# Weight preparation moved out of the activation slots into the second image buffer, split per tap set across engines, with a two-block identity and re-cut start-up semaphores

A Trainium2 kernel in raw Bass, reviewed for correctness before it was run.

## The reference

~~~python
import numpy as np
import jax
import jax.numpy as jnp
def _softmax(x, axis=-1):
    return jax.nn.softmax(x, axis=axis)
def _gelu(x):
    return jax.nn.gelu(x, approximate=True)
def _silu(x):
    return jax.nn.silu(x)
def _sigmoid(x):
    return jax.nn.sigmoid(x)
def _layernorm(x, axis=-1, eps=1e-5):
    m = jnp.mean(x, axis=axis, keepdims=True)
    v = jnp.var(x, axis=axis, keepdims=True)
    return (x - m) / jnp.sqrt(v + eps)
def _scatter_add(tgt, idx, src, axis=0):
    return tgt.at[idx].add(src)
def _segment_sum(src, seg, n):
    return jax.ops.segment_sum(src, seg, n)
kernel_name = 'mk_conv_preact_d1_conv_nchw64_01a86f'
def setup_inputs(seed: int = 0):
    np.random.seed(seed)
    _w = jnp.asarray
    def _rec_inputs():
        import jax
        import jax.numpy as jnp
        _gk = jax.random.key(seed)
        x = -0.000125 + 0.9999 * jax.random.normal(jax.random.fold_in(_gk, 1), (2048, 64, 16, 16), jnp.float32)
        return x
    x = _rec_inputs()
    def _L0_conv_setup():
        import jax
        import jax.numpy as jnp
        import numpy as np
        DST_R = np.array([1, 1, 2, 3, 4, 4, 6, 7, 8, 10, 11, 12, 14, 14, 15, 16, 17, 17, 16, 15, 14, 14, 12, 10, 8, 6, 4, 4, 3, 2])
        DST_C = np.array([3, 5, 7, 9, 10, 11, 13, 13, 14, 15, 15, 16, 15, 16, 15, 14, 13, 11, 9, 7, 6, 5, 3, 2, 1, 0, 0, 1, 1, 2])
        SRC_R = np.array([13, 13, 14, 15, 16, 16, 6, 7, 8, 10, 11, 12, 2, 2, 3, 4, 5, 5, 4, 3, 2, 2, 12, 10, 8, 6, 16, 16, 15, 14])
        SRC_C = np.array([15, 5, 7, 9, 10, 11, 1, 1, 2, 3, 3, 4, 3, 4, 3, 2, 1, 11, 9, 7, 6, 5, 15, 14, 13, 12, 12, 13, 13, 14])
        _UP = np.zeros((4, 4), np.float32)
        _UP[[0, 0, 1, 2, 2], [0, 1, 1, 1, 2]] = 1
        _LEFT = np.zeros((4, 4), np.float32)
        _LEFT[[1, 2, 2, 2, 3], [1, 0, 1, 2, 1]] = 1
        _RIGHT = np.zeros((4, 4), np.float32)
        _RIGHT[[1, 2, 2, 2, 3], [1, 1, 2, 3, 3]] = 1
        def _out_mask():
            m = np.ones((16, 16), np.float32)
            for i in range(9):
                m[i, 7 + i:16] = 0
            for i in range(7):
                m[9 + i, 0:i + 1] = 0
            m[0, 4:7] = 0
            m[1, 6:8] = 0
            m[2, 8] = 0
            m[3, 9] = 0
            m[6, 12] = 0
            m[7, 13] = 0
            m[8, 14] = 0
            m[9, 14] = 0
            m[10, 14] = 0
            m[11, 15] = 0
            m[13:, 14:] = 0
            m[15, 13] = 0
            m[15, 7:9] = 0
            m[13, 5] = 0
            m[14, 6] = 0
            m[8, 0] = 0
            m[9, 1] = 0
            m[7, 0] = 0
            m[3, 0] = 0
            m[0:3, 0:2] = 0
            m[0, 2] = 0
            return m
        OUT_MASK = _out_mask()
        def _conv(x, w, b):
            y = jax.lax.conv_general_dilated(x, w, window_strides=(2, 2), padding='VALID', dimension_numbers=('NCHW', 'OIHW', 'NCHW'))
            return y + b[None, :, None, None]
        key = jax.random.key(seed)
        ks = jax.random.split(key, 7)
        B, C, O = (2048, 64, 64)
        x = jax.random.normal(ks[0], (B, C, 16, 16), dtype=jnp.float32)
        w_up = jax.random.normal(ks[1], (O, C, 4, 4), dtype=jnp.float32) * 0.05
        b_up = jax.random.normal(ks[2], (O,), dtype=jnp.float32) * 0.05
        w_left = jax.random.normal(ks[3], (O, C, 4, 4), dtype=jnp.float32) * 0.05
        b_left = jax.random.normal(ks[4], (O,), dtype=jnp.float32) * 0.05
        w_right = jax.random.normal(ks[5], (O, C, 4, 4), dtype=jnp.float32) * 0.05
        b_right = jax.random.normal(ks[6], (O,), dtype=jnp.float32) * 0.05
        return {'x': x, 'w_up': w_up, 'b_up': b_up, 'w_left': w_left, 'b_left': b_left, 'w_right': w_right, 'b_right': b_right}
    _L0_conv_all = _L0_conv_setup()
    _L0_conv_in = {k: v for k, v in _L0_conv_all.items() if k in ('w_up', 'b_up', 'w_left', 'b_left', 'w_right', 'b_right', )}
    del _L0_conv_all
    return {
        "x": x,
        "L0_conv_w_up": _L0_conv_in["w_up"],
        "L0_conv_b_up": _L0_conv_in["b_up"],
        "L0_conv_w_left": _L0_conv_in["w_left"],
        "L0_conv_b_left": _L0_conv_in["b_left"],
        "L0_conv_w_right": _L0_conv_in["w_right"],
        "L0_conv_b_right": _L0_conv_in["b_right"],
    }
def reference(x, L0_conv_w_up, L0_conv_b_up, L0_conv_w_left, L0_conv_b_left, L0_conv_w_right, L0_conv_b_right):
    import jax
    import jax.numpy as jnp
    def _L0_conv_ref(x, w_up, b_up, w_left, b_left, w_right, b_right):
        import jax
        import jax.numpy as jnp
        import numpy as np
        DST_R = np.array([1, 1, 2, 3, 4, 4, 6, 7, 8, 10, 11, 12, 14, 14, 15, 16, 17, 17, 16, 15, 14, 14, 12, 10, 8, 6, 4, 4, 3, 2])
        DST_C = np.array([3, 5, 7, 9, 10, 11, 13, 13, 14, 15, 15, 16, 15, 16, 15, 14, 13, 11, 9, 7, 6, 5, 3, 2, 1, 0, 0, 1, 1, 2])
        SRC_R = np.array([13, 13, 14, 15, 16, 16, 6, 7, 8, 10, 11, 12, 2, 2, 3, 4, 5, 5, 4, 3, 2, 2, 12, 10, 8, 6, 16, 16, 15, 14])
        SRC_C = np.array([15, 5, 7, 9, 10, 11, 1, 1, 2, 3, 3, 4, 3, 4, 3, 2, 1, 11, 9, 7, 6, 5, 15, 14, 13, 12, 12, 13, 13, 14])
        _UP = np.zeros((4, 4), np.float32)
        _UP[[0, 0, 1, 2, 2], [0, 1, 1, 1, 2]] = 1
        _LEFT = np.zeros((4, 4), np.float32)
        _LEFT[[1, 2, 2, 2, 3], [1, 0, 1, 2, 1]] = 1
        _RIGHT = np.zeros((4, 4), np.float32)
        _RIGHT[[1, 2, 2, 2, 3], [1, 1, 2, 3, 3]] = 1
        def _out_mask():
            m = np.ones((16, 16), np.float32)
            for i in range(9):
                m[i, 7 + i:16] = 0
            for i in range(7):
                m[9 + i, 0:i + 1] = 0
            m[0, 4:7] = 0
            m[1, 6:8] = 0
            m[2, 8] = 0
            m[3, 9] = 0
            m[6, 12] = 0
            m[7, 13] = 0
            m[8, 14] = 0
            m[9, 14] = 0
            m[10, 14] = 0
            m[11, 15] = 0
            m[13:, 14:] = 0
            m[15, 13] = 0
            m[15, 7:9] = 0
            m[13, 5] = 0
            m[14, 6] = 0
            m[8, 0] = 0
            m[9, 1] = 0
            m[7, 0] = 0
            m[3, 0] = 0
            m[0:3, 0:2] = 0
            m[0, 2] = 0
            return m
        OUT_MASK = _out_mask()
        def _conv(x, w, b):
            y = jax.lax.conv_general_dilated(x, w, window_strides=(2, 2), padding='VALID', dimension_numbers=('NCHW', 'OIHW', 'NCHW'))
            return y + b[None, :, None, None]
        xp = jnp.pad(x, ((0, 0), (0, 0), (1, 1), (1, 1)))
        xp = xp.at[:, :, DST_R, DST_C].set(xp[:, :, SRC_R, SRC_C])
        up = _conv(xp, w_up * jnp.asarray(_UP), b_up)
        left = _conv(xp, w_left * jnp.asarray(_LEFT), b_left)
        right = _conv(xp, w_right * jnp.asarray(_RIGHT), b_right)
        B, O = (up.shape[0], up.shape[1])
        out = jnp.zeros((B, O, 16, 16), x.dtype)
        out = out.at[:, :, 0::2, 0::2].set(up)
        out = out.at[:, :, 1::2, 0::2].set(left)
        out = out.at[:, :, 1::2, 1::2].set(right)
        return out * jnp.asarray(OUT_MASK)
    def _gn(v, G=32, eps=1e-5):
        B_, C_, H_, W_ = v.shape
        g = v.reshape(B_, G, C_ // G, H_, W_)
        m = jnp.mean(g, axis=(2, 3, 4), keepdims=True)
        s = jnp.var(g, axis=(2, 3, 4), keepdims=True)
        return ((g - m) / jnp.sqrt(s + eps)).reshape(v.shape)
    def _ln_c(v, eps=1e-6):
        m = jnp.mean(v, axis=1, keepdims=True)
        s = jnp.var(v, axis=1, keepdims=True)
        return (v - m) / jnp.sqrt(s + eps)
    def _ln_t(v, eps=1e-5):
        m = jnp.mean(v, axis=-1, keepdims=True)
        s = jnp.var(v, axis=-1, keepdims=True)
        return (v - m) / jnp.sqrt(s + eps)
    def _to_tokens(v):
        B_, C_, H_, W_ = v.shape
        return v.reshape(B_, C_, H_ * W_).transpose(0, 2, 1)
    def _from_tokens(t, like):
        B_, C_, H_, W_ = like.shape
        return t.transpose(0, 2, 1).reshape(B_, C_, H_, W_)
    x = x + _L0_conv_ref(_gn(x), L0_conv_w_up, L0_conv_b_up, L0_conv_w_left, L0_conv_b_left, L0_conv_w_right, L0_conv_b_right)
    return x
_drawn_inputs = setup_inputs
def setup_inputs(seed=0):
    import zlib
    import numpy as np
    out = dict(_drawn_inputs(seed))
    spreads = {}
    factors = {'L0_conv_b_up': 3.672, 'L0_conv_b_left': 3.646, 'L0_conv_b_right': 3.064}
    for name, (base, spread) in spreads.items():
        noise = np.random.default_rng([zlib.crc32(name.encode()), seed]).standard_normal(out[name].shape)
        drawn = base * np.exp(spread * noise) if base else spread * noise
        out[name] = jnp.asarray(drawn.astype(out[name].dtype))
    for name, factor in factors.items():
        out[name] = (out[name] * factor).astype(out[name].dtype)
    return out
~~~

## The kernel before

This version passed the check below.

~~~python
from contextlib import ExitStack
import concourse.bass as bass
import numpy as np
from concourse import mybir
F32 = mybir.dt.float32
F16 = mybir.dt.float16
ALU = mybir.AluOpType
ACT = mybir.ActivationFunctionType
AX = mybir.AxisListType
P = 128
B, C, HW = 2048, 64, 16
PIX = HW * HW
G = 16
NCHUNK = B // (2 * G)
SLOTS = 8
LAG = 2
GD = 8
GD0 = 9
EPS = 1e-5
GROUP = 2 * PIX
TP = 18
T_PAIR = 17 * TP
def t_at(r, c):
    return TP * (r - 1) + c
UP, LEFT, RIGHT = range(3)
TAPS = [
    [(0, 0), (0, 1), (1, 1), (2, 1), (2, 2)],
    [(1, 1), (2, 0), (2, 1), (2, 2), (3, 1)],
    [(1, 1), (2, 1), (2, 2), (2, 3), (3, 3)],
]
OUT_AT = [(0, 0), (1, 0), (1, 1)]
NT = 5
NTAP = 3 * NT
BANKS = [
    [(UP, 2, 0, 3, 2, 1, 6), (UP, 3, 0, 2, 2, 1, 6)],
    [(LEFT, 2, 0, 2, 2, 1, 6), (LEFT, 3, 1, 2, 2, 1, 6), (LEFT, 1, 1, 2, 5, 2, 4)],
    [(RIGHT, 3, 0, 2, 2, 1, 6), (RIGHT, 2, 0, 1, 2, 1, 6), (RIGHT, 1, 0, 2, 5, 3, 4)],
    [(RIGHT, 4, 1, 1, 2, 1, 7), (RIGHT, 0, 1, 2, 7, 3, 2), (UP, 1, 1, 2, 6, 3, 3), (LEFT, 0, 1, 2, 7, 4, 2)],
]
CROSSED = (False, True, False, True)
NB = len(BANKS)
BANK_COLS = [sum(r[3] * r[6] for r in rects) * G for rects in BANKS]
BANK_AT = [sum(BANK_COLS[:j]) for j in range(NB)]
QUARTER = G // 4
WRAPS = [
    (t_at(1, 3), t_at(13, 15), [(13 * TP + 13, -11 * TP - 11, 2), (TP - 1, TP - 1, 4)]),
    (t_at(1, 5), t_at(13, 5), [(13 * TP, -11 * TP, 2), (TP + 2, TP + 2, 4)]),
    (t_at(6, 0), t_at(6, 12), [(13, -11, 2), (2 * TP + 1, 2 * TP + 1, 4)]),
    (t_at(4, 1), t_at(16, 13), [(10 * TP + 5, -14 * TP - 7, 2), (9, -3, 2)]),
    (t_at(7, 13), t_at(7, 1), [(4 * TP + 2, 4 * TP + 2, 2)]),
]
PREP_BANKS = 8
STAT_OPS = 9
def view(tensor, at, dims, first=0, parts=P):
    full = tensor[:, ]
    row = full.ap[0][0]
    return bass.AP(full.tensor, full.offset + first * row + at, [[row, parts]] + [list(d) for d in dims])
def hex_conv(nc, x, w_up, b_up, w_left, b_left, w_right, b_right, out):
    ctx = ExitStack()
    with ctx:
        def sb(name, shape, dt):
            return ctx.enter_context(nc.sbuf_tensor(name, shape, dt))
        def sem(name):
            return ctx.enter_context(nc.semaphore(name))
        x_dram = x.rearrange("(n g h) c r q -> n (h c) g (r q)", g=G, h=2)
        out_dram = out.rearrange("(n g h) c r q -> n (h c) g (r q)", g=G, h=2)
        xs = sb("xs", [P, SLOTS, G * PIX], F32)
        tn = [sb(f"tn{b}", [P, G * T_PAIR], F32) for b in range(2)]
        wts = sb("wts", [P, NTAP, C], F32)
        res = sb("res", [P, sum(BANK_COLS)], F32)
        ident = sb("ident", [C, C], F32)
        blank = sb("blank", [P, P], F16)
        bias = sb("bias", [P, 3], F32)
        stats = sb("stats", [P, 2, G, 3], F32)
        mate = sb("mate", [P, G, 3], F32)
        gap = sb("gap", [P, G], F32)
        gap2 = sb("gap2", [P, G], F32)
        msum = sb("msum", [P, G], F32)
        m2 = sb("m2", [P, G], F32)
        var = sb("var", [P, G], F32)
        std = sb("std", [P, G], F32)
        warm = sb("warm", [C, 1], F32)
        small = sb("small", [P, 3, G], F32)
        rstd = sb("rstd", [P, G], F32)
        nmr = sb("nmr", [P, G], F32)
        psum = [ctx.enter_context(nc.psum_tensor(f"bank{j}", [P, 512], F32)) for j in range(2 * NB)]
        raw = xs[0:C, SLOTS - 1, 0:3 * C * 16]
        raw_v = raw.rearrange("p (t c k) -> p t c k", t=3, k=16)
        used = xs[0:C, SLOTS - 2, 0:(NTAP + 2) * C]
        used_v = used.rearrange("p (n c) -> p n c", c=C)
        loaded = [sem(f"loaded{s}") for s in range(SLOTS)]
        stored = [sem(f"stored{s}") for s in range(SLOTS)]
        w_loaded = sem("w_loaded")
        b_loaded = sem("b_loaded")
        quarter = [sem(f"quarter{n}") for n in range(3)]
        cleared = sem("cleared")
        taps_used = sem("taps_used")
        bn_done = sem("bn_done")
        stat_step = sem("stat_step")
        var_ready = sem("var_ready")
        std_ready = sem("std_ready")
        norm_ready = sem("norm_ready")
        t_dve = sem("t_dve")
        t_act = sem("t_act")
        t_ready = sem("t_ready")
        turned = sem("turned")
        bank_full = [sem(f"bank_full{j}") for j in range(NB)]
        bank_empty = sem("bank_empty")
        bank_added = sem("bank_added")
        def t_image(b, g):
            return view(tn[b], g * T_PAIR + t_at(1, 1), [(TP, HW), (1, HW)])
        def wait_t_free(engine, k):
            if k < 2:
                engine.wait_ge(cleared, 2)
            else:
                for j in (2, 3):
                    engine.wait_ge(bank_full[j], 2 * (k - 1))
        def x_image(s, g):
            return xs[:, s, g * PIX:(g + 1) * PIX].rearrange("p (r q) -> p r q", q=HW)
        block = ctx.enter_context(nc.Block())
        @block.sync
        def _(sp):
            def load(k):
                s = k % SLOTS
                sp.dma_start(xs[:, s, :].rearrange("p (g q) -> p g q", g=G), x_dram[k]).then_inc(loaded[s], 16)
            def store(k):
                s = k % SLOTS
                sp.wait_ge(bank_added, NB * (k + 1))
                sp.dma_start(out_dram[k], xs[:, s, :].rearrange("p (g q) -> p g q", g=G)).then_inc(stored[s], 16)
            for n in range(4):
                pairs = slice(QUARTER * n, QUARTER * (n + 1))
                sp.dma_start(xs[:, 0, :].rearrange("p (g q) -> p g q", g=G)[:, pairs],
                             x_dram[0][:, pairs]).then_inc(quarter[n] if n < 3 else loaded[0], 16)
            for t, w in enumerate((w_up, w_left, w_right)):
                sp.dma_start(raw[:, t * C * 16:(t + 1) * C * 16],
                             w.rearrange("o c a b -> o (c a b)")).then_inc(w_loaded, 16)
            load(1)
            load(2)
            for t, b in enumerate((b_up, b_left, b_right)):
                for h in range(2):
                    sp.dma_start(bias[C * h:C * h + C, t:t + 1],
                                 b.rearrange("(o a) -> o a", a=1)).then_inc(b_loaded, 16)
            for k in range(3, SLOTS - 2):
                load(k)
            sp.wait_ge(bank_empty, PREP_BANKS)
            load(SLOTS - 2)
            for k in range(NCHUNK - 1):
                store(k)
                if k == 0:
                    load(SLOTS - 1)
                elif k + SLOTS - 1 < NCHUNK:
                    sp.wait_ge(stored[(k - 1) % SLOTS], 16 * ((k - 1) // SLOTS + 1))
                    load(k + SLOTS - 1)
            for half in range(2):
                pairs = slice(G // 2 * half, G // 2 * (half + 1))
                sp.wait_ge(bank_added, NB * (NCHUNK + half))
                sp.dma_start(out_dram[NCHUNK - 1][:, pairs],
                             xs[:, SLOTS - 1, :].rearrange("p (g q) -> p g q", g=G)[:, pairs]
                             ).then_inc(stored[SLOTS - 1], 16)
            for s in range(SLOTS):
                sp.wait_ge(stored[s], 16 * (NCHUNK // SLOTS + (s == SLOTS - 1)))
        @block.vector
        def _(dve):
            def bn(k, u0, u1):
                if k >= NCHUNK:
                    return
                s = k % SLOTS
                if u0 == 0 and k:
                    dve.wait_ge(loaded[s], 16 * (k // SLOTS + 1))
                for u in range(u0, u1):
                    both = view(xs, (s * G + 2 * u) * PIX, [(1, PIX), (PIX, 2)])
                    last = nc.vector.bn_stats(stats[:, k % 2, 2 * u:2 * u + 2].rearrange("p g a -> p (g a)"), both)
                if u1 == G // 2:
                    last.then_inc(bn_done, 1)
            def moments(k, ahead):
                done = STAT_OPS * k
                own = stats[:, k % 2]
                nc.vector.stream_shuffle(mate[:].rearrange("p g a -> p (g a)"), own.rearrange("p g a -> p (g a)"),
                                         [p ^ 1 for p in range(32)]).then_inc(stat_step, 1)
                bn(ahead, 0, 1)
                dve.wait_ge(stat_step, done + 1)
                nc.vector.tensor_tensor(gap[:], own[:, :, 1], mate[:, :, 1], ALU.subtract).then_inc(stat_step, 1)
                nc.vector.tensor_tensor(m2[:], own[:, :, 2], mate[:, :, 2], ALU.add).then_inc(stat_step, 1)
                nc.vector.tensor_tensor(msum[:], own[:, :, 1], mate[:, :, 1], ALU.add).then_inc(stat_step, 1)
                dve.wait_ge(stat_step, done + 2)
                nc.vector.scalar_tensor_tensor(gap2[:], gap[:], float(PIX // 2), gap[:],
                                               op0=ALU.mult, op1=ALU.mult).then_inc(stat_step, 1)
                bn(ahead, 1, 2)
                dve.wait_ge(stat_step, done + 5)
                nc.vector.scalar_tensor_tensor(var[:], gap2[:], EPS * GROUP, m2[:],
                                               op0=ALU.add, op1=ALU.add).then_inc(var_ready, 1)
                bn(ahead, 2, 4)
            def norms(k, ahead):
                done = STAT_OPS * k + 5
                dve.wait_ge(std_ready, k + 1)
                nc.vector.reciprocal(small[:, 0], std[:]).then_inc(stat_step, 1)
                bn(ahead, 4, 5)
                dve.wait_ge(stat_step, done + 1)
                nc.vector.scalar_tensor_tensor(small[:, 1], var[:], -0.5 / GROUP, small[:, 0],
                                               op0=ALU.mult, op1=ALU.mult).then_inc(stat_step, 1)
                bn(ahead, 5, 6)
                dve.wait_ge(stat_step, done + 2)
                nc.vector.tensor_tensor(small[:, 2], small[:, 1], small[:, 0], ALU.mult).then_inc(stat_step, 1)
                bn(ahead, 6, 7)
                dve.wait_ge(stat_step, done + 3)
                nc.vector.scalar_tensor_tensor(rstd[:], small[:, 2], 1.5, small[:, 0],
                                               op0=ALU.add, op1=ALU.mult).then_inc(stat_step, 1)
                bn(ahead, 7, 8)
                dve.wait_ge(stat_step, done + 4)
                nc.vector.scalar_tensor_tensor(nmr[:], msum[:], -0.5, rstd[:],
                                               op0=ALU.mult, op1=ALU.mult).then_inc(norm_ready, 1)
            def t_pairs(b, s, g0, g1):
                for g in range(g0, g1):
                    last = nc.vector.tensor_scalar(t_image(b, g), x_image(s, g), rstd[:, g:g + 1], nmr[:, g:g + 1],
                                                   ALU.mult, ALU.add)
                return last
            def normalise(k, pairs=GD):
                dve.wait_ge(norm_ready, k + 1)
                wait_t_free(dve, k)
                t_pairs(k % 2, k % SLOTS, 0, pairs).then_inc(t_dve, 1)
            for n in range(4):
                if n < 3:
                    dve.wait_ge(quarter[n], 16)
                else:
                    dve.wait_ge(loaded[0], 16)
                bn(0, QUARTER // 2 * n, QUARTER // 2 * (n + 1))
            dve.wait_ge(bn_done, 1)
            moments(0, NCHUNK)
            norms(0, NCHUNK)
            normalise(0, GD0)
            bn(1, 0, G // 2)
            dve.wait_ge(bn_done, 2)
            for k in range(1, NCHUNK):
                moments(k, k + 1)
                norms(k, k + 1)
                normalise(k)
                if k + 1 < NCHUNK:
                    dve.wait_ge(bn_done, k + 2)
        @block.scalar
        def _(act):
            def root(k):
                act.wait_ge(var_ready, k + 1)
                nc.scalar.activation(std[:], var[:], ACT.Sqrt, scale=1.0 / GROUP).then_inc(std_ready, 1)
            def normalise(k, g0):
                act.wait_ge(norm_ready, k + 1)
                wait_t_free(act, k)
                for g in range(g0, G):
                    last = nc.scalar.activation(t_image(k % 2, g), x_image(k % SLOTS, g), ACT.Identity,
                                                bias=nmr[:, g:g + 1], scale=rstd[:, g:g + 1])
                last.then_inc(t_act, 1)
            def unload_weights(j):
                act.wait_ge(turned, j + 1)
                for h in range(2):
                    rows = slice(C * h, C * h + C)
                    m0, m1 = (1 if h + j == 0 else 0), min(2, NTAP + 1 - h - 2 * j)
                    n0 = 2 * j - 1 + h
                    last = nc.scalar.copy(wts[rows, n0 + m0:n0 + m1],
                                psum[j][rows, 0:2 * C].rearrange("p (n o) -> p n o", n=2)[:, m0:m1])
                last.then_inc(bank_empty, 1)
            def evacuate(k, b, j, pairs=G):
                act.wait_ge(bank_full[j], 2 * (k + 1))
                if k:
                    act.wait_ge(bank_added, NB * (k - 1) + j + 1)
                at = 0
                for n, rect in enumerate(BANKS[j]):
                    if n and rect[0] == BANKS[j][n - 1][0]:
                        continue
                    cols = sum(q[3] * q[6] * pairs for q in BANKS[j][n:] if q[0] == rect[0])
                    for to, frm in (((0, C), (C, 0)) if CROSSED[j] else ((None, None),)):
                        onto = slice(0, P) if to is None else slice(to, to + C)
                        banks = slice(0, P) if to is None else slice(frm, frm + C)
                        last = nc.scalar.activation(res[onto, BANK_AT[j] + at:BANK_AT[j] + at + cols],
                                                    psum[NB * b + j][banks, at:at + cols], ACT.Identity,
                                                    bias=bias[onto, rect[0]:rect[0] + 1])
                    at += cols
                last.then_inc(bank_empty, 1)
            act.wait_ge(cleared, 2)
            nc.scalar.activation(warm[:], ident[:, 0:1], ACT.Sqrt)
            root(0)
            act.wait_ge(w_loaded, 16 * 3)
            for t in range(3):
                for n, (a, b) in enumerate(TAPS[t]):
                    last = nc.scalar.copy(used_v[:, 1 + t * NT + n], raw_v[:, t, :, 4 * a + b])
            last.then_inc(taps_used, 1)
            normalise(0, GD0)
            for j in range(PREP_BANKS):
                unload_weights(j)
            root(1)
            normalise(1, GD)
            act.wait_ge(b_loaded, 16 * 6)
            for k in range(LAG, NCHUNK):
                root(k)
                for j in range(NB):
                    evacuate(k - LAG, k % 2, j)
                normalise(k, GD)
            for k in range(NCHUNK - LAG, NCHUNK + 1):
                for j in range(NB):
                    evacuate(k, k % 2, j, G if k < NCHUNK - 1 else G // 2)
        @block.gpsimd
        def _(pool):
            nc.gpsimd.memset(blank[:].bitcast(F32), 0.0)
            nc.gpsimd.memset(ident[:], 0.0).then_inc(cleared, 1)
            for at in (0, (NTAP + 1) * C):
                nc.gpsimd.memset(used[:, at:at + C], 0.0)
            for t in tn:
                nc.gpsimd.memset(view(t, t_at(1, 17), [(T_PAIR, G), (TP, HW), (1, 2)]), 0.0)
                nc.gpsimd.memset(view(t, t_at(1, 0), [(T_PAIR, G), (1, 1)]), 0.0)
                nc.gpsimd.memset(view(t, t_at(17, 1), [(T_PAIR, G), (1, TP - 1)]), 0.0)
            pool.wait_ge(cleared, 1)
            nc.gpsimd.affine_select(out=ident[:], in_=ident[:], compare_op=ALU.not_equal, fill=1.0,
                                    base=0, pattern=[[-1, C]], channel_multiplier=1).then_inc(cleared, 1)
            def add(k, s, j, g0=0, pairs=G):
                pool.wait_ge(bank_empty, PREP_BANKS + NB * k + j + 1)
                at = BANK_AT[j]
                for t, r0, c0, rows, dr, dc, w in BANKS[j]:
                    x0 = (s * G + g0) * PIX + HW * (2 * r0 + OUT_AT[t][0]) + 2 * c0 + OUT_AT[t][1]
                    xstep = 2 * HW * dr + 2 * dc
                    onto = view(xs, x0, [(PIX, pairs), (xstep, rows), (2, w)])
                    last = nc.gpsimd.tensor_tensor(onto, view(res, at, [(rows * w, pairs), (w, rows), (1, w)]),
                                                   onto, ALU.add)
                    at += rows * w * pairs
                last.then_inc(bank_added, 1)
            def wrap(k):
                b = k % 2
                pool.wait_ge(t_dve, k + 1)
                pool.wait_ge(t_act, k + 1)
                for dst, src, dims in WRAPS:
                    last = nc.gpsimd.tensor_copy(view(tn[b], dst, [(T_PAIR, G)] + [(d, n) for d, _, n in dims]),
                                                 view(tn[b], src, [(T_PAIR, G)] + [(d, n) for _, d, n in dims]))
                last.then_inc(t_ready, 1)
            for k in range(NCHUNK):
                if k >= LAG:
                    for j in range(NB):
                        add(k - LAG, (k - LAG) % SLOTS, j)
                wrap(k)
            for j in range(NB):
                add(NCHUNK - LAG, (NCHUNK - LAG) % SLOTS, j)
            for half in range(2):
                for j in range(NB):
                    add(NCHUNK - 1 + half, SLOTS - 1, j, G // 2 * half, G // 2)
        @block.tensor
        def _(pe):
            pe.wait_ge(taps_used, 1)
            pe.wait_ge(cleared, 2)
            for j in range(PREP_BANKS):
                for n in range(2 * j, 2 * j + 2):
                    last = nc.tensor.matmul(psum[j][:, (n - 2 * j) * C:(n - 2 * j + 1) * C],
                                            used[:, n * C:n * C + P],
                                            ident[:], start=True, stop=True)
                last.then_inc(turned, 1)
            pe.wait_ge(bank_empty, PREP_BANKS)
            def taps(b, rect, tap, g0, pairs, first):
                t, r0, c0, rows, dr, dc, w = rect
                r, c = 2 * r0 + tap[0], 2 * c0 + tap[1]
                return view(tn[b], g0 * T_PAIR + t_at(r, c),
                            [(T_PAIR, pairs), (2 * TP * dr + 2 * dc, rows), (2, w)], first, C)
            def bank_taps(b, bank, j, g0, pairs):
                at = 0
                for q, rect in enumerate(BANKS[j]):
                    cols = rect[3] * rect[6] * pairs
                    for n, tap in enumerate(TAPS[rect[0]]):
                        yield cols
                        for first in (0, C):
                            to = C - first if CROSSED[j] else first
                            last = nc.tensor.matmul(
                                psum[bank + j][to:to + C, at:at + cols],
                                wts[first:first + C, NT * rect[0] + n, :],
                                taps(b, rect, tap, g0, pairs, first), start=(q == 0 and n == 0),
                                stop=(n == NT - 1), skip_group_check=True)
                            if q == len(BANKS[j]) - 1 and n == NT - 1:
                                last.then_inc(bank_full[j], 1)
                    at += cols
                yield 0
            def gate(j):
                nc.tensor.matmul(psum[j][:, BANK_COLS[j % NB]:BANK_COLS[j % NB] + 2], blank[:], blank[:, 0:2],
                                 start=True, stop=True, skip_group_check=True)
            def convolve(k, b, bank=None, g0=0, pairs=G):
                bank = NB * (b if bank is None else bank)
                for js in ((0, 1), (2, 3)):
                    pe.wait_ge(bank_empty, NB * k + js[1] + 1)
                    gate(bank + js[0])
                    work = [bank_taps(b, bank, j, g0, pairs) for j in js]
                    spent = [0, 0]
                    cols = [next(w) for w in work]
                    while any(cols):
                        n = min((m for m in range(2) if cols[m]), key=lambda m: spent[m])
                        spent[n] += cols[n]
                        cols[n] = next(work[n])
            with pe.Fori(0, NCHUNK // 2 - 1) as i:
                for b in range(2):
                    pe.wait_ge(t_ready, 2 * i + b + 1)
                    convolve(2 * i + b, b)
            pe.wait_ge(t_ready, NCHUNK - 1)
            convolve(NCHUNK - 2, 0)
            pe.wait_ge(t_ready, NCHUNK)
            for half in range(2):
                convolve(NCHUNK - 1 + half, 1, 1 - half, G // 2 * half, G // 2)
_INS = ["x", "L0_conv_w_up", "L0_conv_b_up", "L0_conv_w_left", "L0_conv_b_left", "L0_conv_w_right", "L0_conv_b_right"]
def kernel(**inputs):
    import concourse.bacc as _bacc
    from concourse.bass_utils import run_bass_kernel_spmd as _run
    nc = _bacc.Bacc("TRN2", target_bir_lowering=False, num_devices=1,
                     dynamic_dma_scratch_size=4096)
    arrays, args = {}, []
    for name in _INS:
        a = np.ascontiguousarray(inputs[name])
        arrays[f"in_{name}"] = a
        args.append(nc.dram_tensor(f"in_{name}", a.shape, mybir.dt.from_np(a.dtype), kind="ExternalInput").ap())
    shape = arrays["in_x"].shape
    out = nc.dram_tensor("out_0", shape, F32, kind="ExternalOutput").ap()
    hex_conv(nc, *args, out)
    r = _run(nc, [arrays], core_ids=[0])
    return r.results[0]["out_0"]
~~~

## The change

The change shortens the start of the kernel. The three raw weight tensors and their gathered taps are staged in `tn[1]`, so `xs` slots 6 and 7 are free and all eight activation slots can be loaded at once. UP and LEFT taps are gathered on GpSimd and RIGHT on ScalarE. Each tap set gets its own `w_loaded`, `taps_used` and `turned` semaphore, and TensorE transposes the taps into both partition halves through an identity held in both halves. Three wide copies then replace the eight narrower unload steps, and VectorE takes one more image pair of the first chunk.

~~~diff
--- before.py
+++ after.py
@@ -14,9 +14,9 @@
 NCHUNK = B // (2 * G)
 SLOTS = 8
 LAG = 2
 GD = 8
-GD0 = 9
+GD0 = 10
 EPS = 1e-5
 GROUP = 2 * PIX
 TP = 18
 T_PAIR = 17 * TP
@@ -48,9 +48,10 @@
     (t_at(6, 0), t_at(6, 12), [(13, -11, 2), (2 * TP + 1, 2 * TP + 1, 4)]),
     (t_at(4, 1), t_at(16, 13), [(10 * TP + 5, -14 * TP - 7, 2), (9, -3, 2)]),
     (t_at(7, 13), t_at(7, 1), [(4 * TP + 2, 4 * TP + 2, 2)]),
 ]
-PREP_BANKS = 8
+PREP_BANKS = 2 * NB
+W_AT = ((0, 0), (C, 0), (0, 1))
 STAT_OPS = 9
 def view(tensor, at, dims, first=0, parts=P):
     full = tensor[:, ]
     row = full.ap[0][0]
@@ -67,9 +68,9 @@
         xs = sb("xs", [P, SLOTS, G * PIX], F32)
         tn = [sb(f"tn{b}", [P, G * T_PAIR], F32) for b in range(2)]
         wts = sb("wts", [P, NTAP, C], F32)
         res = sb("res", [P, sum(BANK_COLS)], F32)
-        ident = sb("ident", [C, C], F32)
+        ident = sb("ident", [P, C], F32)
         blank = sb("blank", [P, P], F16)
         bias = sb("bias", [P, 3], F32)
         stats = sb("stats", [P, 2, G, 3], F32)
         mate = sb("mate", [P, G, 3], F32)
@@ -83,41 +84,52 @@
         small = sb("small", [P, 3, G], F32)
         rstd = sb("rstd", [P, G], F32)
         nmr = sb("nmr", [P, G], F32)
         psum = [ctx.enter_context(nc.psum_tensor(f"bank{j}", [P, 512], F32)) for j in range(2 * NB)]
-        raw = xs[0:C, SLOTS - 1, 0:3 * C * 16]
-        raw_v = raw.rearrange("p (t c k) -> p t c k", t=3, k=16)
-        used = xs[0:C, SLOTS - 2, 0:(NTAP + 2) * C]
-        used_v = used.rearrange("p (n c) -> p n c", c=C)
+        def w_raw(t):
+            at = C * 16 * W_AT[t][1]
+            return tn[1][W_AT[t][0]:W_AT[t][0] + C, at:at + C * 16]
+        def w_used(t, n):
+            at = 2 * C * 16 + C * (NT * W_AT[t][1] + n)
+            return tn[1][W_AT[t][0]:W_AT[t][0] + C, at:at + C]
         loaded = [sem(f"loaded{s}") for s in range(SLOTS)]
         stored = [sem(f"stored{s}") for s in range(SLOTS)]
-        w_loaded = sem("w_loaded")
+        w_loaded = [sem(f"w_loaded{t}") for t in range(3)]
         b_loaded = sem("b_loaded")
         quarter = [sem(f"quarter{n}") for n in range(3)]
         cleared = sem("cleared")
-        taps_used = sem("taps_used")
+        identity = sem("identity")
+        edges_clear = sem("edges_clear")
+        taps_used = [sem(f"taps_used{t}") for t in range(3)]
         bn_done = sem("bn_done")
         stat_step = sem("stat_step")
         var_ready = sem("var_ready")
         std_ready = sem("std_ready")
         norm_ready = sem("norm_ready")
         t_dve = sem("t_dve")
         t_act = sem("t_act")
         t_ready = sem("t_ready")
-        turned = sem("turned")
+        turned = [sem(f"turned{t}") for t in range(3)]
         bank_full = [sem(f"bank_full{j}") for j in range(NB)]
         bank_empty = sem("bank_empty")
         bank_added = sem("bank_added")
         def t_image(b, g):
             return view(tn[b], g * T_PAIR + t_at(1, 1), [(TP, HW), (1, HW)])
         def wait_t_free(engine, k):
-            if k < 2:
-                engine.wait_ge(cleared, 2)
+            if k == 0:
+                engine.wait_ge(cleared, 3)
+            elif k == 1:
+                engine.wait_ge(edges_clear, 1)
             else:
                 for j in (2, 3):
                     engine.wait_ge(bank_full[j], 2 * (k - 1))
         def x_image(s, g):
             return xs[:, s, g * PIX:(g + 1) * PIX].rearrange("p (r q) -> p r q", q=HW)
+        def gather_taps(copy, t):
+            raw = w_raw(t).rearrange("p (c k) -> p c k", k=16)
+            for n, (a, b) in enumerate(TAPS[t]):
+                last = copy(w_used(t, n), raw[:, :, 4 * a + b])
+            return last
         block = ctx.enter_context(nc.Block())
         @block.sync
         def _(sp):
             def load(k):
@@ -131,25 +143,20 @@
                 pairs = slice(QUARTER * n, QUARTER * (n + 1))
                 sp.dma_start(xs[:, 0, :].rearrange("p (g q) -> p g q", g=G)[:, pairs],
                              x_dram[0][:, pairs]).then_inc(quarter[n] if n < 3 else loaded[0], 16)
             for t, w in enumerate((w_up, w_left, w_right)):
-                sp.dma_start(raw[:, t * C * 16:(t + 1) * C * 16],
-                             w.rearrange("o c a b -> o (c a b)")).then_inc(w_loaded, 16)
+                sp.dma_start(w_raw(t), w.rearrange("o c a b -> o (c a b)")).then_inc(w_loaded[t], 16)
             load(1)
             load(2)
             for t, b in enumerate((b_up, b_left, b_right)):
                 for h in range(2):
                     sp.dma_start(bias[C * h:C * h + C, t:t + 1],
                                  b.rearrange("(o a) -> o a", a=1)).then_inc(b_loaded, 16)
-            for k in range(3, SLOTS - 2):
+            for k in range(3, SLOTS):
                 load(k)
-            sp.wait_ge(bank_empty, PREP_BANKS)
-            load(SLOTS - 2)
             for k in range(NCHUNK - 1):
                 store(k)
-                if k == 0:
-                    load(SLOTS - 1)
-                elif k + SLOTS - 1 < NCHUNK:
+                if 0 < k < NCHUNK - SLOTS + 1:
                     sp.wait_ge(stored[(k - 1) % SLOTS], 16 * ((k - 1) // SLOTS + 1))
                     load(k + SLOTS - 1)
             for half in range(2):
                 pairs = slice(G // 2 * half, G // 2 * (half + 1))
@@ -247,17 +254,12 @@
                 for g in range(g0, G):
                     last = nc.scalar.activation(t_image(k % 2, g), x_image(k % SLOTS, g), ACT.Identity,
                                                 bias=nmr[:, g:g + 1], scale=rstd[:, g:g + 1])
                 last.then_inc(t_act, 1)
-            def unload_weights(j):
-                act.wait_ge(turned, j + 1)
-                for h in range(2):
-                    rows = slice(C * h, C * h + C)
-                    m0, m1 = (1 if h + j == 0 else 0), min(2, NTAP + 1 - h - 2 * j)
-                    n0 = 2 * j - 1 + h
-                    last = nc.scalar.copy(wts[rows, n0 + m0:n0 + m1],
-                                psum[j][rows, 0:2 * C].rearrange("p (n o) -> p n o", n=2)[:, m0:m1])
-                last.then_inc(bank_empty, 1)
+            def unload_weights(t):
+                act.wait_ge(turned[t], 1)
+                return nc.scalar.copy(wts[:, NT * t:NT * (t + 1), :],
+                                      psum[t][:, 0:NT * C].rearrange("p (n o) -> p n o", o=C))
             def evacuate(k, b, j, pairs=G):
                 act.wait_ge(bank_full[j], 2 * (k + 1))
                 if k:
                     act.wait_ge(bank_added, NB * (k - 1) + j + 1)
@@ -274,18 +276,16 @@
                                                     bias=bias[onto, rect[0]:rect[0] + 1])
                     at += cols
                 last.then_inc(bank_empty, 1)
             act.wait_ge(cleared, 2)
-            nc.scalar.activation(warm[:], ident[:, 0:1], ACT.Sqrt)
+            nc.scalar.activation(warm[:], ident[0:C, 0:1], ACT.Sqrt)
             root(0)
-            act.wait_ge(w_loaded, 16 * 3)
-            for t in range(3):
-                for n, (a, b) in enumerate(TAPS[t]):
-                    last = nc.scalar.copy(used_v[:, 1 + t * NT + n], raw_v[:, t, :, 4 * a + b])
-            last.then_inc(taps_used, 1)
+            act.wait_ge(w_loaded[RIGHT], 16)
+            gather_taps(nc.scalar.copy, RIGHT).then_inc(taps_used[RIGHT], 1)
             normalise(0, GD0)
-            for j in range(PREP_BANKS):
-                unload_weights(j)
+            for t in range(2):
+                unload_weights(t)
+            unload_weights(RIGHT).then_inc(bank_empty, PREP_BANKS)
             root(1)
             normalise(1, GD)
             act.wait_ge(b_loaded, 16 * 6)
             for k in range(LAG, NCHUNK):
@@ -299,17 +299,25 @@
         @block.gpsimd
         def _(pool):
             nc.gpsimd.memset(blank[:].bitcast(F32), 0.0)
             nc.gpsimd.memset(ident[:], 0.0).then_inc(cleared, 1)
-            for at in (0, (NTAP + 1) * C):
-                nc.gpsimd.memset(used[:, at:at + C], 0.0)
-            for t in tn:
-                nc.gpsimd.memset(view(t, t_at(1, 17), [(T_PAIR, G), (TP, HW), (1, 2)]), 0.0)
-                nc.gpsimd.memset(view(t, t_at(1, 0), [(T_PAIR, G), (1, 1)]), 0.0)
-                nc.gpsimd.memset(view(t, t_at(17, 1), [(T_PAIR, G), (1, TP - 1)]), 0.0)
             pool.wait_ge(cleared, 1)
             nc.gpsimd.affine_select(out=ident[:], in_=ident[:], compare_op=ALU.not_equal, fill=1.0,
                                     base=0, pattern=[[-1, C]], channel_multiplier=1).then_inc(cleared, 1)
+            pool.wait_ge(cleared, 2)
+            nc.gpsimd.affine_select(out=ident[:], in_=ident[:], compare_op=ALU.not_equal, fill=1.0,
+                                    base=-C, pattern=[[-1, C]], channel_multiplier=1).then_inc(identity, 1)
+            def clear_edges(t):
+                nc.gpsimd.memset(view(t, t_at(1, 17), [(T_PAIR, G), (TP, HW), (1, 2)]), 0.0)
+                nc.gpsimd.memset(view(t, t_at(1, 0), [(T_PAIR, G), (1, 1)]), 0.0)
+                return nc.gpsimd.memset(view(t, t_at(17, 1), [(T_PAIR, G), (1, TP - 1)]), 0.0)
+            clear_edges(tn[0]).then_inc(cleared, 1)
+            for t in (UP, LEFT):
+                pool.wait_ge(w_loaded[t], 16)
+                gather_taps(nc.gpsimd.tensor_copy, t).then_inc(taps_used[t], 1)
+            for t in range(3):
+                pool.wait_ge(turned[t], 1)
+            clear_edges(tn[1]).then_inc(edges_clear, 1)
             def add(k, s, j, g0=0, pairs=G):
                 pool.wait_ge(bank_empty, PREP_BANKS + NB * k + j + 1)
                 at = BANK_AT[j]
                 for t, r0, c0, rows, dr, dc, w in BANKS[j]:
@@ -339,16 +347,17 @@
                 for j in range(NB):
                     add(NCHUNK - 1 + half, SLOTS - 1, j, G // 2 * half, G // 2)
         @block.tensor
         def _(pe):
-            pe.wait_ge(taps_used, 1)
-            pe.wait_ge(cleared, 2)
-            for j in range(PREP_BANKS):
-                for n in range(2 * j, 2 * j + 2):
-                    last = nc.tensor.matmul(psum[j][:, (n - 2 * j) * C:(n - 2 * j + 1) * C],
-                                            used[:, n * C:n * C + P],
-                                            ident[:], start=True, stop=True)
-                last.then_inc(turned, 1)
+            pe.wait_ge(identity, 1)
+            for t in range(3):
+                rows = slice(W_AT[t][0], W_AT[t][0] + C)
+                pe.wait_ge(taps_used[t], 1)
+                for n in range(NT):
+                    for to in (0, C):
+                        last = nc.tensor.matmul(psum[t][to:to + C, n * C:(n + 1) * C], w_used(t, n), ident[rows, :],
+                                                start=True, stop=True, skip_group_check=True)
+                last.then_inc(turned[t], 1)
             pe.wait_ge(bank_empty, PREP_BANKS)
             def taps(b, rect, tap, g0, pairs, first):
                 t, r0, c0, rows, dr, dc, w = rect
                 r, c = 2 * r0 + tap[0], 2 * c0 + tap[1]
~~~

## The check

The check is the build for the chip, then a run in the instruction-level simulator with its race detector on. The run must end, and the outputs must be finite and agree with the reference within bounds. The ways it can end:

A. it passes
B. a data race: two accesses to the same memory (SBUF, PSUM or DRAM) that nothing orders, a PSUM bank conflict among them
C. a semaphore race: a wait that different increments can meet, or an increment or clear that is not ordered with a wait and can change what the wait sees
D. deadlock or hang: instructions wait on each other for ever, whether the build finds the cycle, the simulator stops, or the run times out
E. NaN or inf turns up in an output or on the way
F. wrong values: finite, but they differ from the reference by more than the check allows
G. a read of memory that was never written or still holds another tile's data, or an access out of bounds
H. the build refuses the kernel: no space, an operand or instruction that the hardware rules do not allow, or a check of the builder such as low-precision accumulation
I. the chip stops the program with an error

## The review, before the run

**`ident`, the place that deserves the least trust.** It is now built in three GpSimd steps. The memset takes `cleared` to 1. The first `affine_select` (`base=0`) takes it to 2. After `pool.wait_ge(cleared, 2)`, a second `affine_select` (`base=-C`) runs and signals `identity`.

The second select has `out=ident[:]`, so it rewrites all 128 partitions and 64 columns, including the rows whose values do not change.

- TensorE waits for `identity`, so its reads are ordered.
- ScalarE still has `act.wait_ge(cleared, 2)` and then `nc.scalar.activation(warm[:], ident[0:C, 0:1], ACT.Sqrt)`. That reads partitions 0–63, column 0.
- Count 2 used to mean that `ident` was finished. It now means only that the first select is done.
- The same count releases both the ScalarE read and the GpSimd rewrite.
- ScalarE does not wait for `identity` before the read, and GpSimd waits for nothing from ScalarE before the write.

The bytes overlap and neither order is enforced. The values happen to be equal and `warm` is never read, so results are unaffected, but a race detector sees an unordered read and write. Only a detector that looks at actual overlap in time could miss it, for example if an activation table load delays the read.

**Staging in `tn[1]`.** Each row has 4896 elements.
- Raw UP and LEFT use columns 0–1023 on opposite partition halves. Raw RIGHT uses 1024–2047 on the lower half.
- Taps use 2048–2367 for UP and LEFT, and 2368–2687 for RIGHT. Nothing overlaps.
- Each gather waits for its own `w_loaded[t]` at 16, and TensorE waits for each `taps_used[t]`.
- GpSimd waits for all three `turned[t]` before `clear_edges(tn[1])`. This covers its own reads, ScalarE's reads (through `taps_used[RIGHT]`) and TensorE's reads.
- Both writers of chunk 1 wait for `edges_clear`. The bytes are ordered.

**`tn[0]`.** Its edge clear takes `cleared` to 3, and `wait_t_free` at `k == 0` waits for 3. The three memsets plus the image interior cover all 306 elements per pair. Safe.

**Transposes.** `w_used(t, n)` is [64 o, 64 c]. Multiplied with the identity block on the same rows it gives [c, o], written at partition 0 and again at 64. LEFT uses rows 64–127, where the second select places its ones. Five taps take 320 of 512 columns. Every matmul starts and stops its own group, so a bit clear by a later start loses no data. `wts[:, NT*t:NT*(t+1), :]` receives both halves, as before.

**PSUM.** TensorE fills banks 0, 1 and 2 in turn, and ScalarE reads bank t after `turned[t]`. `pe.wait_ge(bank_empty, PREP_BANKS)` holds the convolution until the last unload. Banks 3–7 are now untouched beforehand, but the first convolution matmul in each bank and partition half has start set.

**`bank_empty`.** One increment of 8 replaces eight of 1. Later waits, `NB*k + js[1] + 1` on TensorE and `PREP_BANKS + NB*k + j + 1` on GpSimd, keep their meaning. An increment above 1 on a compute instruction is a small build doubt.

**Loads.** Slots 0–7 load without waits, since nothing else uses slots 6 and 7 now. With `NCHUNK` 64, `0 < k < 57` loads chunks 8 to 63, each after the slot's store. The final store counts are unchanged.

**Deadlock.** ScalarE's RIGHT gather comes after `root(0)`, which needs only VectorE and the loads. GpSimd's wait for `turned[RIGHT]` needs that gather and TensorE. TensorE needs `identity` and the UP and LEFT taps, which GpSimd finishes earlier. There is no cycle.

**Numerics.** The arithmetic is unchanged; `GD0 = 10` only moves one pair from ScalarE to VectorE.

Chances: A 13%, B 78%, C 2%, D 1%, E 1%, F 1%, G 1%, H 3%, I 0%.

Forecast: B

## The result

The version failed with a data race.

~~~text
RaceCondition: Single-core race (core 0)
WRITE(ident) without proper synchronization with prior op READ(ident) which is Activation instruction #1, but this WRITE is only synchronized with Activation instructions through #0.
Prior Instruction I-2890 : ACT Activation wait:S[cleared]>=2 out=[dt.float32@warm_set:[[1, 64], [1, 1]]] in=[dt.float32@ident_set:[[64, 64], [1, 1]], 0, 1, 0] func=ActivationFunctionType.Sqrt 
Current Instruction I-4907 :  PL TensorScalarAffineSelect out=[dt.float32@ident_set:[[64, 128], [1, 64]]] in=[R[Pool_val_1065353216_4908], dt.float32@ident_set:[[64, 128], [1, 64]]] base=-64 pattern=[[-1, 64]] channel_multiplier=1 compare_op=AluOpType.not_equal fill_value=nan  update:S[identity]++1
~~~

## The repair

A later version passed the same check. Against the failing version:

~~~diff
--- before.py
+++ after.py
@@ -124,10 +124,10 @@
                     engine.wait_ge(bank_full[j], 2 * (k - 1))
         def x_image(s, g):
             return xs[:, s, g * PIX:(g + 1) * PIX].rearrange("p (r q) -> p r q", q=HW)
-        def gather_taps(copy, t):
+        def gather_taps(t):
             raw = w_raw(t).rearrange("p (c k) -> p c k", k=16)
             for n, (a, b) in enumerate(TAPS[t]):
-                last = copy(w_used(t, n), raw[:, :, 4 * a + b])
+                last = nc.scalar.copy(w_used(t, n), raw[:, :, 4 * a + b])
             return last
         block = ctx.enter_context(nc.Block())
         @block.sync
@@ -276,11 +276,12 @@
                                                     bias=bias[onto, rect[0]:rect[0] + 1])
                     at += cols
                 last.then_inc(bank_empty, 1)
-            act.wait_ge(cleared, 2)
+            act.wait_ge(identity, 1)
             nc.scalar.activation(warm[:], ident[0:C, 0:1], ACT.Sqrt)
+            for t in range(3):
+                act.wait_ge(w_loaded[t], 16)
+                gather_taps(t).then_inc(taps_used[t], 1)
             root(0)
-            act.wait_ge(w_loaded[RIGHT], 16)
-            gather_taps(nc.scalar.copy, RIGHT).then_inc(taps_used[RIGHT], 1)
             normalise(0, GD0)
             for t in range(2):
                 unload_weights(t)
@@ -311,9 +312,6 @@
                 nc.gpsimd.memset(view(t, t_at(1, 0), [(T_PAIR, G), (1, 1)]), 0.0)
                 return nc.gpsimd.memset(view(t, t_at(17, 1), [(T_PAIR, G), (1, TP - 1)]), 0.0)
             clear_edges(tn[0]).then_inc(cleared, 1)
-            for t in (UP, LEFT):
-                pool.wait_ge(w_loaded[t], 16)
-                gather_taps(nc.gpsimd.tensor_copy, t).then_inc(taps_used[t], 1)
             for t in range(3):
                 pool.wait_ge(turned[t], 1)
             clear_edges(tn[1]).then_inc(edges_clear, 1)
~~~

## Which parts matter

Each of these was run through the same check:

- only the part of the repair at lines 314 to 316 (from `for t in (UP, LEFT):`) of the failing version: failed with a data race, as before

## Why

The fault is one number that changed its meaning. In the version before, the memset of `ident` raised `cleared` to 1 and the only `affine_select` raised it to 2. After that nothing wrote `ident`, so `act.wait_ge(cleared, 2)` meant that the identity was finished.

The change adds a second select, because `ident` now has 128 partitions with a block of ones in each half. Count 2 is still raised by the first select. GpSimd then executes `pool.wait_ge(cleared, 2)` and the select with `base=-C`, which signals `identity`. ScalarE kept `act.wait_ge(cleared, 2)` in front of `nc.scalar.activation(warm[:], ident[0:C, 0:1], ACT.Sqrt)`.

One increment therefore releases both a ScalarE read of partitions 0 to 63, column 0, and a GpSimd write of all 128 partitions and 64 columns. ScalarE does not wait for `identity` before reading, and GpSimd waits for nothing from ScalarE before writing.

The message says exactly this. The prior operation is the `Activation` with `wait:S[cleared]>=2`, reading `[[64, 64], [1, 1]]` of `ident`. The current one is the `TensorScalarAffineSelect` with `base=-64` and `update:S[identity]++1`, which is the second select since `C` is 64. The read is Activation instruction #1, and the write is "only synchronized with Activation instructions through #0". GpSimd has no evidence at that point that any Activation has finished.

By the ordering in the code, the line of the repair that removes the race is `act.wait_ge(identity, 1)` in place of `act.wait_ge(cleared, 2)`. `identity` is raised by the last write of `ident`, so the read now follows every write. This is a real ordering edge and not merely a way to quiet the checker.

The other lines move the UP and LEFT gathers from GpSimd to ScalarE, put all three gathers, RIGHT included, before `root(0)`, and drop the `copy` argument. They do not touch `ident`. The one part that was run, removing the GpSimd loop at lines 314 to 316, still failed with a data race as before, so that removal does not cure the fault. It also leaves nothing to raise `taps_used[UP]` and `taps_used[LEFT]`, for which TensorE waits, so it is not a complete version by itself.

The evidence does not settle two things. Changing the wait alone, with the gathers left on GpSimd, was not run. The ordering argument says it removes the reported race, but the report names only one race, so it cannot show that the GpSimd gathers would have passed. The message of the partial run is not printed either; that it was the same pair of instructions is inferred from the unchanged code and the words "as before".

## On a chip

By the code, no harm to the output is expected: in partitions 0 to 63 the second select's condition `p - 64 - column` is never zero, so it rewrites the values already there, and `warm` is never read. The Trainium skill's architecture overview calls unsynchronised access to the same memory by two engines a real hazard, but nothing shown says that this SBUF overlap raises an error or returns anything but the old or equal new values, and no chip run is shown.

## The review in hindsight

The review was right, and its named cause is the pair of instructions in the tool's message. The deciding step was to recount `cleared` by its producers in the new code and to see that "Count 2 used to mean that `ident` was finished. It now means only that the first select is done." It then looked for an edge in both directions and found none.

It also did not let the harmless values close the matter. It noted that the values are equal and that `warm` is never read, yet judged by overlapping bytes and missing order, which is how the checker reported it.

Its side doubt, an increment above 1 on a compute instruction, is closed by the repaired version, which passed with `.then_inc(bank_empty, PREP_BANKS)` unchanged.

## What to carry to other kernels

When a step is added to the chain that builds a buffer, recount what every existing wait on that chain's semaphore now proves, and move each reader that needs the finished buffer to the count raised by the last write. Check the footprint of the added write as well: one that covers the whole tile conflicts with readers of the part it leaves unchanged. A read whose result is thrown away, such as a warm-up, still needs an order, since the race detector goes by bytes and not by values.
